# A change to a kernel

A Trainium2 kernel in raw Bass. Each change is traced through the code before it is run; then its result is given, and at the end why.

## The inputs

The reference program's inputs, by name, type and shape:

~~~text
x: float32 [6250, 256]
src: int32 [206250]
dst: int32 [206250]
L0_gnn_Wq: float32 [256, 25]
L0_gnn_bq: float32 [25]
L0_gnn_Wk: float32 [256, 25]
L0_gnn_bk: float32 [25]
L0_mix_Wq: float32 [256, 256]
L0_mix_bq: float32 [256]
L0_mix_Wk: float32 [256, 256]
L0_mix_bk: float32 [256]
L0_mix_Wv: float32 [256, 256]
L0_mix_bv: float32 [256]
L0_mix_Wo: float32 [256, 256]
L0_mix_bo: float32 [256]
L0_mix_W1: float32 [256, 1024]
L0_mix_b1: float32 [1024]
L0_mix_W2: float32 [1024, 256]
L0_mix_b2: float32 [256]
L0_mix_ln1_g: float32 [256]
L0_mix_ln1_b: float32 [256]
L0_mix_ln2_g: float32 [256]
L0_mix_ln2_b: float32 [256]
L0_ffn_router_w: float32 [8, 256]
L0_ffn_w1: float32 [8, 256, 256]
L0_ffn_b1: float32 [8, 256]
L0_ffn_w2: float32 [8, 256, 256]
L0_ffn_b2: float32 [8, 256]
~~~

## The kernel

This version passes the check below. Parts that the changes do not touch are left out, as marked.

~~~python
from contextlib import ExitStack
import numpy as np
import concourse.bass as bass
from concourse import mybir
F32 = mybir.dt.float32
BF16 = mybir.dt.bfloat16
I32 = mybir.dt.int32
U32 = mybir.dt.uint32
ALU = mybir.AluOpType
ACT = mybir.ActivationFunctionType
AX = mybir.AxisListType
P = 128
NODES, D = 6250, 256
NB = (NODES + P - 1) // P
# ... lines 15 to 18 left out
NT = TPP * P
CH = 36
GT = 6
NG = CH // GT
PT = 4
NP = CH // PT
RING = 3
SM = 25
ROW = 284
C1, CQ, CW = D, D + 1, D + 1 + SM
AGG = D + 1
HEADS, HD = 8, 32
FF = 1024
FC = FF // P
EXP = 8
EPS = 1e-5
D_CHAIN = 61
BIG = float(2.0 ** 100)
FAR = 1 << 14
R_BO, R_G1, R_B1, R_G2, R_B2, R_F2 = [D * i for i in range(6)]
R_END = 6 * D
R_BK, R_BV, R_BQK = 0, D, 2 * D
# ... lines 41 to 48 stand in the diff
def chain_of(eng, signal, step, fence=None):
    semaphore, per = signal
    count = [0]
    def tick(ins):
        count[0] += 1
        ins.then_inc(semaphore, 1)
        return count[0]
    def wait(n=None):
        eng.wait_ge(semaphore, at(signal, step, count[0] if n is None else n))
    def link(ins, hold=False):
        tick(ins)
        wait()
        if hold:
            fence()
    def close():
        assert count[0] == per, (count[0], per)
    return tick, wait, link, close
def graph_block(nc, xpad, src_t, dst_t, dst_n, rowvec, firstvec, colvec, wqk, wq, wkv, wo, w1, w2, rw, ew1, ew2, eb2, out):
    ctx = ExitStack()
    with ctx:
        def sb(name, shape, dt=F32):
            return ctx.enter_context(nc.sbuf_tensor(name, shape, dt))
        def ps(name, shape, dt=F32):
            return ctx.enter_context(nc.psum_tensor(name, shape, dt))
        def sem(name):
            return ctx.enter_context(nc.semaphore(name))
        def sig(name, per=1):
            return sem(name), per
# ... lines 77 to 82 left out
        xall = flat[:, 0:NB * D].rearrange("p (b d) -> p b d", d=D)
        o = NB * D
        t_max, t_min, t_idx, t_tmp = [flat[:, o + i * NT:o + (i + 1) * NT] for i in range(4)]
        farm = sb("far_mask", [P, 2, CH, P], BF16)
        onehot = sb("onehot_t", [P, CH, P], BF16)
        wgt = sb("weights", [P, RING * PT, P])
        mx = sb("max_partial", [P, GT, P])
        mxr = sb("max_rows", [P, P])
# ... lines 91 to 98 stand in the diff
        own = sb("own_rows", [P, 2, ROW])
        acc = sb("aggregate", [P, 2, AGG])
        shift2 = sb("shift_parts", [P, 2], BF16)
        sm = sb("softmax_cols", [P, 2, 8])
        iota_b = sb("iota_b", [P, P], BF16)
# ... lines 104 to 119 left out
        rv = sb("row_vectors", [P, R_END])
# ... lines 121 to 138 left out
        xt = sb("xn_t", [P, 2, P])
        qm = sb("q_min", [P, 2, P])
        den = sb("attn_den", [P, 2, HEADS])
        att = sb("attn", [P, D])
        rowsum = sb("block_rows", [P, 4, D])
        y1, x1, xr, xm = [rowsum[:, i, :] for i in range(4)]
# ... lines 145 to 148 left out
        hex_ = hff[:, :, :].rearrange("p (a b c) n -> p a b c n", a=2, b=2)
        res = sb("result", [P, D])
        lns = sb("ln_small", [P, 3, 12])
        rt = sb("router", [P, 4, EXP])
        rts = sb("router_small", [P, 8])
        ridx = sb("router_idx", [P, 8], U32)
        ct = sb("combine_t", [EXP, P])
        iota8 = sb("iota8", [P, EXP])
        rl = sb("inv_sum", [P, 1])
        b_t = [ps(f"bank_t{i}", [P, GT, P], BF16) for i in range(2)]
        b_s = ps("bank_scores", [P, 512])
# ... lines 160 to 165 stand in the diff
        kva_ps = b_a[:, 0:2 * (P + 1)].rearrange("p (c n) -> p c n", c=2)
        s_wload, s_xload, s_dn = sem("weights_loaded"), sem("x_loaded"), sem("dst_tiles_loaded")
        s_const = sem("constants_ready")
        s_pool = sem("pool_constants_ready")
        s_rng_w, s_rng_r, s_trng = sem("tile_range_stored"), sem("tile_range_loaded"), sem("tile_range_ready")
        s_blk, s_blk_w, s_ctl = sem("block_range_ready"), sem("block_range_stored"), sem("control_loaded")
        s_set = sem("dve_setup_chain")
        s_kvz, s_kvm = sem("kv_zeroed"), sem("kv_blocks_ready")
        f_xn, f_tr, f_xt, f_kv = sig("f_xn_ready"), sig("f_transposed"), sig("f_xt_ready"), sig("f_kv_ready")
        f_km, f_ke, f_kphi, f_acc = sig("f_kmin_ready"), sig("f_kexp_ready"), sig("f_kphi_ready"), sig("f_kv_added")
        f_qkb, f_q, f_row = sig("f_qk_biased"), sig("f_q_ready"), sig("f_row_ready")
        f_st = [sem("f_rows_stored0"), sem("f_rows_stored1")]
# ... lines 178 to 187 stand in the diff
                "ke": sig(f"{tag}_keys_spread", NG),
                "ku": sig(f"{tag}_keys_used", NG),
                "mx": sig(f"{tag}_max_rows_ready"),
                "mt": sig(f"{tag}_max_transposed"),
                "sh": sig(f"{tag}_shift_ready"),
                "me": sig(f"{tag}_shift_spread"),
                "eb": sig(f"{tag}_exp_bias_ready"),
                "es": sig(f"{tag}_old_scale_ready"),
# ... lines 196 to 202 stand in the diff
        v_meet = sem("v_engines_meet")
        s_fence = sem("wait_carried")
        d_x = [sem("d_x_loaded0"), sem("d_x_loaded1")]
        d_out = sem("d_out_stored")
        (d_t1, d_xt, d_q, d_qm, d_qe, d_qphi, d_at, d_att, d_t2, d_attT, d_o, d_x1, d_t3, d_x1T) = [
            sig("d_" + n) for n in ("xn_transposed", "xn_t_ready", "q_ready", "qmin_ready", "qexp_ready", "qphi_ready",
                                    "attn_ready", "attn_normed", "attn_transposed", "attn_t_ready", "wo_ready",
                                    "x1_ready", "x1_transposed", "x1_t_ready")]
        d_f1, d_h, d_f2, d_xm, d_t4, d_xmT = [
            sig("d_" + n, k) for n, k in (("ff1_ready", 2), ("relu_ready", 2), ("ff2_ready", 1), ("xm_ready", 1),
                                          ("xm_transposed", 1), ("xm_t_ready", 1))]
        d_lg, d_nm, d_re, d_cb, d_ct, d_ctT, d_cb2 = [
            sig("d_" + n) for n in ("logits_ready", "logit_max_ready", "router_exp_ready", "combine_ready",
                                    "combine_transposed", "combine_t_ready", "combine_b2_ready")]
        d_eh, d_eg, d_ey, d_eu = [sig("d_" + n, EXP // 2) for n in ("expert_h_ready", "expert_gelu_ready",
# ... lines 218 to 223 stand in the diff
            first(0, 0, 0)
            with eng.Fori(0, (NB - 1) // 2) as i:
                step(i * 2 + 1, 1, i)
                step(i * 2 + 2, 0, i + 1)
            last(NB, 1, (NB - 1) // 2)
        def pipeline(eng, front, step, last):
            front(0, 0, 0)
            step(0, 0, 0, dense=False)
# ... lines 232 to 239 stand in the diff
                for p in parts:
                    if stage in p:
                        p[stage]()
        def further_chunks(eng, block, body, counter):
            more = eng.value_load(ctl[0:1, bass.ds(block + P, 1)], min_val=0, max_val=NT // CH)
            with eng.If(more > 0):
                with eng.Fori(0, more) as c:
                    k = eng.snap(counter, min_val=0, max_val=NB * NT // CH)
# ... lines 248 to 257 left out
        def _(sp):
# ... lines 259 to 271 left out
            def store_rows(b, par, h):
                sp.wait_ge(f_row[0], at(f_row, b))
                fence(sp)
                sp.dma_start(table[bass.ds(b * P, P), :], nrow[:, par, :]).then_inc(f_st[par], 16)
                sp.dma_start(knode[bass.ds(b * P, P), :], krow[:, par, :]).then_inc(f_st[par], 16)
            loop_steps(sp, store_rows, store_rows, lambda *a: None)
            sp.wait_ge(f_st[0], 32 * ((NB + 1) // 2))
            sp.wait_ge(f_st[1], 32 * (NB // 2))
# ... lines 280 to 296 stand in the diff
                    sp.wait_ge(M["agg"][0], at(M["agg"], s - 2))
                    fence(sp)
                sp.dma_start(own[:, par, :], table[bass.ds(s * P, P), :]).then_inc(M["own"][par], 16)
            def load_x(b, par):
                sp.dma_start(xd[:, par, 0, :], xpad[bass.ds(b * P, P), :]).then_inc(d_x[par], 16)
# ... lines 302 to 327 stand in the diff
                step(i * 2 + 2, 0)
            step(NB - 2, 1, ahead=False)
            step(NB - 1, 0, ahead=False, nxt=False)
            store(NB - 1)
            sp.wait_ge(d_out, 16 * NB)
        @block.gpsimd
        def _(pool):
            nc.gpsimd.iota(iota_i[:, :], pattern=[[1, NT]], base=0, channel_multiplier=0).then_inc(s_pool, 1)
            nc.gpsimd.iota(coli[:, 0:1], pattern=[[0, 1]], base=0, channel_multiplier=P).then_inc(s_pool, 1)
            nc.gpsimd.memset(identf[:, :], 0.0).then_inc(s_pool, 1)
            pool.wait_ge(s_pool, 3)
            nc.gpsimd.affine_select(out=identf[:, :], in_=identf[:, :], compare_op=ALU.not_equal, fill=1.0, base=0,
                                    pattern=[[-1, P]], channel_multiplier=1).then_inc(s_pool, 1)
            counter = pool.alloc_register("v_count_pool")
            pool.reg_mov(counter, 0)
            pool.wait_ge(s_ctl, 16)
# ... lines 344 to 386 stand in the diff
                             (rv, rowvec.broadcast_to([P, R_END])), (cv, colvec),
                             (s_wq, wq), (s_wo, wo), (s_w1, w1), (s_w2, w2), (s_rw, rw), (s_e1, ew1), (s_e2, ew2),
                             (s_eb2, eb2)):
                full = tuple(slice(None) for _ in dst.shape)
                act.dma_start(dst[full], src).then_inc(s_wload, 16)
# ... lines 392 to 406 left out
            def onehots(s, G, g):
                act.wait_ge(G["tr"][0], at(G["tr"], s, g + 1))
                nc.scalar.activation(onehot[:, g * GT:(g + 1) * GT, :], b_t[g % 2][:, :, :], ACT.Identity,
                                     bias=1.0, scale=1.0 / BIG).then_inc(G["oh"][0], 1)
            def weights(s, par, G, q, first=False):
                if q == 0:
                    act.wait_ge(G["eb"][0], at(G["eb"], s))
                    nc.scalar.activation(sm[:, par, 5:6], sm[:, par, 4:5], ACT.Exp).then_inc(G["es"][0], 1)
# ... lines 415 to 427 left out
            def dense_parts(b):
                def evac(dst, src, ready, done):
                    act.wait_ge(ready[0], at(ready, b))
                    nc.scalar.activation(dst, src, ACT.Copy).then_inc(done[0], 1)
                def phi():
                    act.wait_ge(d_qm[0], at(d_qm, b))
                    nc.scalar.activation(flat2(qm), flat2(qm), ACT.Exp).then_inc(d_qe[0], 1)
                def relu(half):
                    act.wait_ge(d_f1[0], at(d_f1, b, half + 1))
                    for m in range(4 * half, 4 * half + 4):
                        ins = nc.scalar.activation(hff[:, m, :], b_d[1 + half][:, m % 4 * P:(m % 4 + 1) * P], ACT.Relu,
                                                   bias=cv[:, V_FB1 + m:V_FB1 + m + 1])
                    ins.then_inc(d_h[0], 1)
                def router():
                    act.wait_ge(d_nm[0], at(d_nm, b))
                    nc.scalar.activation(rt[:, 0, :], b_d[0][:, 0:EXP], ACT.Exp, bias=rts[:, 0:1],
                                         accum_out=rts[:, 1:2]).then_inc(d_re[0], 1)
                def gelu(p):
                    act.wait_ge(d_eh[0], at(d_eh, b, p + 1))
                    for e in range(2):
                        for m in range(2):
                            c = V_EB1 + (2 * p + e) * 2 + m
                            ins = nc.scalar.activation(hex_[:, p % 2, e, m, :],
                                                       b_d[1 + p % 2][:, (2 * e + m) * P:(2 * e + m + 1) * P],
                                                       ACT.Gelu, bias=cv[:, c:c + 1])
                    ins.then_inc(d_eg[0], 1)
                turned = lambda ready, done: (lambda: evac(flat2(xt), b_d[0][:, 0:D], ready, done))
                return {
                    "xt": turned(d_t1, d_xt), "q": phi, "attT": turned(d_t2, d_attT), "x1T": turned(d_t3, d_x1T),
                    "f1a": lambda: relu(0), "f1b": lambda: relu(1), "xmT": turned(d_t4, d_xmT), "lg": router,
                    "h0": lambda: gelu(0), "h1": lambda: gelu(1), "h2": lambda: gelu(2), "h3": lambda: gelu(3),
                    "cT": lambda: evac(ct[:, :], b_m[0:EXP, 256:256 + P], d_ct, d_ctT),
                }
            def more(s, par):
                def body(k, c):
                    for g in range(NG):
                        onehots(k, V, g)
# ... lines 465 to 471 stand in the diff
            pipeline(act, lambda s, par, h: in_order(front_parts(s)), step, lambda b, par, h: in_order(dense_parts(b)))
        @block.tensor
        def _(pe):
            pe.wait_ge(s_const, 1)
            pe.matmul(b_a[:, 0:2 * (P + 1)], zero[:, 0:P], zero, start=True, stop=False, skip_group_check=True)
# ... lines 477 to 503 left out
            def turn_mask(s, par, G, g):
                pe.wait_ge(G["far"][0], at(G["far"], s, g + 1))
# ... lines 506 to 518 left out
            def turn_max(s, G):
                pe.wait_ge(G["mx"][0], at(G["mx"], s))
                pe.transpose(b_m[:, 0:P], mxr[:, :], identf[:, :]).then_inc(G["mt"][0], 1)
            def spread_max(s, G):
# ... lines 523 to 525 left out
                ins.then_inc(G["me"][0], 1)
            def front_parts(f, par, h):
                def first_keys():
                    pe.wait_ge(M["key"][par], h * 16 + 16)
                    keys(f, par, M, 0)
                parts = {f"t{g}": (lambda g=g: turn_mask(f, par, M, g)) for g in range(NG)}
# ... lines 532 to 534 left out
            def aggregate(s, par, G, q):
                pe.wait_ge(G["w"][0], at(G["w"], s, q + 1))
                for j in range(q * PT, (q + 1) * PT):
                    ins = pe.matmul(b_a[:, 0:AGG], wgt[:, j % (RING * PT), :], rows[:, par, j, 0:AGG],
                                    start=(j == 0), stop=(j == CH - 1))
                ins.then_inc(G["wu"][0], 1)
            def aggregate_parts(s, par, first):
                def first_group():
                    if not first:
                        pe.wait_ge(M["agg"][0], at(M["agg"], s - 1))
                    aggregate(s, par, M, 0)
# ... lines 546 to 552 stand in the diff
                        ins = pe.transpose(b_d[0][:, c * P:(c + 1) * P], src[:, c * P:(c + 1) * P], identf[:, :])
                    ins.then_inc(done[0], 1)
                def p_t1():
                    if not (isinstance(b, int) and b == 0):
                        pe.wait_ge(d_eu[0], at(d_eu, b - 1))
# ... lines 558 to 601 left out
                def hidden(p):
                    if p >= 2:
                        pe.wait_ge(d_eg[0], at(d_eg, b, p - 1))
                    for e in range(2):
                        for m in range(2):
                            for c in range(2):
                                ins = pe.matmul(b_d[1 + p % 2][:, (2 * e + m) * P:(2 * e + m + 1) * P],
                                                s_e1[:, 2 * p + e, c, m * P:(m + 1) * P], xt[:, c, :],
                                                start=(c == 0), stop=(c == 1))
                    ins.then_inc(d_eh[0], 1)
                def outputs(p):
# ... lines 613 to 623 stand in the diff
                    pe.wait_ge(d_cb[0], at(d_cb, b))
                    pe.transpose(b_m[0:EXP, 256:256 + P], rt[:, 1, :], identf[:, :]).then_inc(d_ct[0], 1)
                def p_b2():
                    pe.wait_ge(d_ctT[0], at(d_ctT, b))
                    pe.matmul(b_m[:, 256:512], ct[:, :], s_eb2[:, :], start=True, stop=True).then_inc(d_cb2[0], 1)
                parts = {f"h{p}": (lambda p=p: hidden(p)) for p in range(EXP // 2)}
                parts.update({f"y{p}": (lambda p=p: outputs(p)) for p in range(EXP // 2)})
# ... lines 631 to 634 left out
            def more(s, par):
                def body(k, c):
                    for g in range(NG):
                        turn_mask(k, par, V, g)
                        if g >= 1:
                            keys(k, par, V, g - 1)
                    keys(k, par, V, NG - 1)
                    turn_max(k, V)
                    spread_max(k, V)
# ... lines 644 to 655 stand in the diff
            _, _, link, _ = chain_of(dve, (s_set, 0), 0)
            v.memset(zero, 0.0).then_inc(s_const, 1)
            link(v.memset(nrow[:, :, :], 0.0))
# ... lines 659 to 666 stand in the diff
            dve.wait_ge(s_pool, 4)
            v.tensor_copy(iota_b[:, :], iota_i[:, 0:P])
            v.tensor_copy(iota8[:, :], iota_i[:, 0:EXP])
            v.tensor_copy(identb[:, :], identf[:, :])
            v.tensor_copy(t_idx, iota_i[:, :])
            v.tensor_scalar(cols[:, 0:1], coli[:, 0:1], 1.0, None, ALU.mult)
            v.tensor_scalar(cols[:, 1:2], coli[:, 0:1], float(P - 1), None, ALU.add)
# ... lines 674 to 692 left out
            mean, var, rstd, nmr, t1, t2 = [lnm[:, i, :] for i in range(6)]
# ... lines 694 to 712 left out
            def f_norm(b, par, h, first=False):
                if not (isinstance(b, int) and b == 0) and not first:
                    dve.wait_ge(f_st[par], h * 32)
                v.tensor_scalar(nrow[:, par, 0:D], xall[:, b, :], rstd[:, bass.ds(b, 1)], nmr[:, bass.ds(b, 1)],
                                ALU.mult, ALU.add).then_inc(f_xn[0], 1)
            def f_rest(b, par):
                tick, wait, link, close = chain_of(dve, f_chain, b)
# ... lines 720 to 734 left out
                v.tensor_reduce(nrow[:, par, CW:CW + 1], qkp[:, :], AX.X, ALU.add).then_inc(f_row[0], 1)
# ... lines 736 to 743 left out
            dve.wait_ge(f_acc[0], at(f_acc, NB - 1))
# ... lines 745 to 747 left out
                    v.tensor_copy(kvm[r, c, r], kva_ps[r, c, r])
                    ins = v.tensor_copy(kvm[r, c, P + q:P + q + 1], kva_ps[r, c, P:P + 1])
            ins.then_inc(s_kvm, 1)
# ... lines 751 to 779 stand in the diff
                        rows[:, par, g * GT:(g + 1) * GT, CQ:CQ + SM].unsqueeze(2).broadcast_to([P, GT, 3, SM]),
                        ALU.mult).then_inc(G["ku"][0], 1)
                    dve.wait_ge(G["ku"][0], at(G["ku"], s, g + 1))
                    link(v.tensor_reduce(score[:, g * GT:(g + 1) * GT], prod[:, :, :], AX.X, ALU.add))
                    for j in range(g * GT, (g + 1) * GT):
                        k = j % GT
# ... lines 786 to 791 left out
                def greatest():
                    wait()
                    v.tensor_reduce(mxr[:, :], mx[:, :, :].rearrange("p k n -> p n k"), AX.X, ALU.max).then_inc(G["mx"][0], 1)
                def shift():
                    if own_loaded is not None:
                        dve.wait_ge(own_loaded, h * 16 + 16)
                    dve.wait_ge(G["mt"][0], at(G["mt"], s))
# ... lines 799 to 805 left out
                    tick(v.tensor_tensor(c(4), start_cols, c(3), ALU.subtract))
                def bias():
                    dve.wait_ge(G["me"][0], at(G["me"], s))
                    spread = b_m[:, P:P + 2 * CH].rearrange("p (j a) -> p j a", a=2)
                    link(v.tensor_tensor(ebias[:, par, :], score[:, :], spread[:, :, 0], ALU.subtract))
                    v.tensor_tensor(ebias[:, par, :], ebias[:, par, :], spread[:, :, 1], ALU.subtract).then_inc(G["eb"][0], 1)
# ... lines 812 to 839 stand in the diff
                link(v.bn_stats(s6, src), hold=True)
                link(v.bn_aggr(lns[:, k, 6:8], s6))
                x = lns[:, k, 7:8]
                link(v.tensor_scalar(x, x, 2.0 ** 26, EPS * 2.0 ** 26, ALU.mult, ALU.add))
                link(v.tensor_scalar(r.bitcast(I32), x.bitcast(I32), -0.5, float(0x5f3759df - 2 ** 31), ALU.mult, ALU.add))
                for factor in (1.0, 2.0, 16.0):
                    link(v.tensor_scalar(t, r, r, x, ALU.mult, ALU.mult))
                    link(v.scalar_tensor_tensor(r, t, -3.0 * factor * factor, r, ALU.add, ALU.mult))
                ins = v.tensor_scalar(dst, src, lns[:, k, 6:7], r, ALU.subtract, ALU.mult)
                if g is not None:
                    link(ins)
# ... lines 851 to 857 stand in the diff
                    next(mask, None)
                    wait()
                    if hold:
                        fence(dve)
# ... lines 862 to 867 left out
                def q_phi():
                    dve.wait_ge(d_qe[0], at(d_qe, b))
                    for m in range(2):
                        ins = v.scalar_tensor_tensor(qm[:, m, :], b_d[1][:, m * P:(m + 1) * P], bq1[:, m:m + 1], qm[:, m, :],
                                                     ALU.add, ALU.max)
                    ins.then_inc(d_qphi[0], 1)
# ... lines 874 to 885 stand in the diff
                                              den[:, 1, 4 * c:4 * c + 4].unsqueeze(2).broadcast_to([P, 4, HD]), ALU.mult)
# ... lines 887 to 894 stand in the diff
                    link(v.scalar_tensor_tensor(xr, acc[:, par, 0:D], rl[:, 0:1], xd[:, par, 0, :], ALU.mult, ALU.add))
                def norm_2_3():
                    dve.wait_ge(d_f2[0], at(d_f2, b))
                    link_mask(v.tensor_tensor(y1, b_d[0][:, 0:D], y1, ALU.add))
# ... lines 899 to 906 stand in the diff
                    dve.wait_ge(d_lg[0], at(d_lg, b))
# ... lines 908 to 925 stand in the diff
                    if p == 3 and not (isinstance(b, int) and b == 0):
                        dve.wait_ge(d_out, b * 16)
# ... lines 928 to 934 stand in the diff
                    dve.wait_ge(d_eu[0], at(d_eu, b, p + 1))
                    if p == 3:
                        close()
                def add_b2():
                    dve.wait_ge(d_cb2[0], at(d_cb2, b))
                    link(v.tensor_tensor(xr, b_m[:, 256:512], xr, ALU.add))
                parts = {f"y{p}": (lambda p=p: add_experts(p)) for p in range(EXP // 2)}
# ... lines 942 to 973 stand in the diff
    g = {k: np.asarray(a) for k, a in inputs.items()}
    halves = lambda w: np.ascontiguousarray(w.reshape(w.shape[0] // P, P, -1).transpose(1, 0, 2))
    column = lambda a: a.reshape(-1, P).T
    edges = np.full(NT * P - EDGES, FAR, g["dst"].dtype)
    dst = np.concatenate([g["dst"], edges])
# ... lines 979 to 1008 left out
~~~

## The check

Each version is built for the chip and then run in the instruction-level simulator with its race detector on. The run must end, and the outputs must be finite and agree with the reference within bounds. A version can fail by a data race, a semaphore race, a deadlock, NaN or inf, wrong values, a read of memory that it has not written, or a refusal by the build. The simulator fills memory that was never written with NaN and refuses most reads of bytes that still belong to an earlier tile. The race detector takes semaphore waits and drains, with what follows from them, as order. Queue order serves between TensorE's matmuls and transposes, except in the row-tile case below; on another engine it does not order a compute instruction's write after an earlier compute instruction's read, whatever the distance. It also counts as data races, when nothing orders them, two engines on one PSUM bank and 32-partition quadrant, reads included; two matmuls from different row tiles of one tiling mode into one bank and quadrant; and two Pool instructions in which different Q7 cores both read or both write the same 16 partitions, the cores being counted from each operand's start partition. A wait on an engine's compute instruction covers its earlier compute instructions. Most reads of SBUF or PSUM bytes last written under another tensor's name are refused, padding included.

## Change 1, to the kernel above

~~~diff
--- before.py
+++ after.py
@@ -41,8 +41,8 @@
 F_END = R_BQK + 2 * SM
 V_BQ, V_FB1, V_EB1 = 0, 2, 2 + FC
 V_END = V_EB1 + 2 * EXP
-ORDER = """xt q w0 qphi att w1 a0 w2 w3 attT a1 w4 a2 o w5 a3 w6 a4 w7 a5 x1T t0 f1a f1b t1 f2 w8 a6 a7 a8 t2 k0 mg t3
-           xmT lg h0 k1 rt t4 h1 cT y0 k2 h2 cb2 t5 y1 k3 h3 k4 y2 k5 mx mt y3 me""".split()
+ORDER = """xt t0 w0 q t1 w1 qphi att k0 a0 w2 attT k1 a1 w3 o w4 t2 a2 w5 a3 w6 a4 w7 x1T f1a f1b k2 t3 f2 a5 w8 a6 a7 a8
+           k3 t4 mg xmT lg h0 rt k4 h1 t5 cT y0 h2 cb2 k5 y1 mx h3 mt y2 me y3""".split()
 def at(signal, step, n=None):
     _, per = signal
     return step * per + (per if n is None else n)
@@ -91,8 +91,8 @@
         prod = sb("score_products", [P, GT, 3 * SM])
         score = sb("scores", [P, CH])
         ebias = sb("exp_bias", [P, 2, CH])
-        src_i = sb("src_idx", [P, 2, CH], I32)
-        dst_i = sb("dst_idx", [P, 2, CH], I32)
+        src_i = sb("src_idx", [P, 3, CH], I32)
+        dst_i = sb("dst_idx", [P, 3, CH], I32)
         dloc = sb("dst_local", [P, CH])
         base = sb("block_base", [P, 2])
         kcur = sb("block_keys", [P, 2, 3 * SM], BF16)
@@ -160,6 +160,7 @@
         b_m = ps("bank_max", [P, 512])
         b_a = ps("bank_agg", [P, 512])
         b_d = [ps(f"bank_d{i}", [P, 512]) for i in range(3)]
+        b_y = [b_d[0], b_a]
         tr_ps = [b_s, b_m]
         kv_ps = [b_d[0], b_d[1]]
         qk_ps = [b_d[2][:, 0:2 * SM], b_d[2][:, 64:64 + 2 * SM]]
@@ -178,10 +179,10 @@
         f_chain = sig("f_dve_chain", 7)
         def graph_signals(tag):
             return {
-                "idx": [sem(f"{tag}_edges_loaded{i}") for i in range(2)],
+                "idx": [sem(f"{tag}_edges_loaded{i}") for i in range(3)],
                 "key": [sem(f"{tag}_keys_loaded{i}") for i in range(2)],
                 "own": [sem(f"{tag}_own_loaded{i}") for i in range(2)],
-                "gat": [[sem(f"{tag}_rows_gathered{i}_{g}") for g in range(NG)] for i in range(2)],
+                "gat": [[sem(f"{tag}_rows_gathered{i}_{g}") for g in range(NG)] for i in range(3)],
                 "far": sig(f"{tag}_far_mask_ready", NG),
                 "tr": sig(f"{tag}_mask_transposed", NG),
                 "oh": sig(f"{tag}_onehot_ready", NG),
@@ -196,7 +197,8 @@
                 "w": sig(f"{tag}_weights_ready", NP),
                 "wu": sig(f"{tag}_weights_used", NP),
                 "agg": sig(f"{tag}_aggregate_ready"),
-                "chain": sig(f"{tag}_dve_chain", 2 * NG + 8),
+                "chain": sig(f"{tag}_dve_chain", 2 * NG + 7),
+                "loc": sig(f"{tag}_dst_local_ready", 2),
             }
         M = graph_signals("m")
         V = graph_signals("v")
@@ -218,6 +220,7 @@
                                                                    "expert_y_ready", "expert_y_used")]
         d_chain = sig("d_dve_chain", D_CHAIN)
         b_sig = sig("block_base_moved")
+        v_again = sig("v_dst_local_restored")
         def fence(eng):
             eng.sem_inc(s_fence, 1)
         def loop_steps(eng, first, step, last):
@@ -232,8 +235,8 @@
             with eng.Fori(0, (NB - 3) // 2) as i:
                 step(i * 2 + 1, 1, i)
                 step(i * 2 + 2, 0, i + 1)
-            step(NB - 2, 1, (NB - 3) // 2)
-            step(NB - 1, 0, (NB - 1) // 2, after=False)
+            step(NB - 2, 1, (NB - 3) // 2, masks_ahead=False)
+            step(NB - 1, 0, (NB - 1) // 2, after=False, masks_ahead=False)
             last(NB - 1, 0, (NB - 1) // 2)
         def in_order(*parts):
             for stage in ORDER:
@@ -280,17 +283,18 @@
             sp.wait_ge(s_ctl, 16)
             counter = sp.alloc_register("v_count_sp")
             sp.reg_mov(counter, 0)
-            def load_edges(s, par, G, extra=0):
+            def load_edges(s, place, G, extra=0):
                 lo = sp.value_load(ctl[0:1, bass.ds(s, 1)], min_val=0, max_val=EDGES // P)
                 tile = nc.s_assert_within(lo + extra, 0, NT - CH, skip_runtime_bounds_check_because=(
                     "a chunk starts at one of its block's tiles, before the padding"))
-                sp.dma_start(src_i[:, par, :], src_t[:, bass.ds(tile, CH)]).then_inc(G["idx"][par], 16)
-                sp.dma_start(dst_i[:, par, :], dst_t[:, bass.ds(tile, CH)]).then_inc(G["idx"][par], 16)
+                sp.dma_start(src_i[:, place, :], src_t[:, bass.ds(tile, CH)]).then_inc(G["idx"][place], 16)
+                sp.dma_start(dst_i[:, place, :], dst_t[:, bass.ds(tile, CH)]).then_inc(G["idx"][place], 16)
             def load(s, par, first=False):
                 if not first:
                     sp.wait_ge(M["eb"][0], at(M["eb"], s - 2))
                     fence(sp)
                 load_edges(s, par, M)
+            def load_keys(s, par):
                 sp.dma_start(kcur[:, par, :], knode[bass.ds(s * P, P), :]).then_inc(M["key"][par], 16)
             def load_own(s, par, first=False):
                 if not first:
@@ -302,26 +306,30 @@
                 sp.dma_start(xd[:, par, 1, :], table[bass.ds(b * P, P), 0:D]).then_inc(d_x[par], 16)
             def more(s, par):
                 def body(k, c):
-                    load_edges(s, par, V, (c + 1) * CH)
+                    load_edges(s, 2, V, (c + 1) * CH)
                 further_chunks(sp, s, body, counter)
             def store(b):
                 sp.wait_ge(d_eu[0], at(d_eu, b))
                 fence(sp)
                 sp.dma_start(out[bass.ds(b * P, P), :], res[:, :]).then_inc(d_out, 16)
             def step(s, par, ahead=True, nxt=True):
+                if ahead:
+                    load(s + 2, par)
                 more(s, par)
                 if ahead:
-                    load(s + 2, par)
+                    load_keys(s + 2, par)
                     load_own(s + 2, par)
                 store(s - 1)
                 if nxt:
                     load_x(s + 1, 1 - par)
             for s in range(2):
                 load(s, s, True)
+                load_keys(s, s)
                 load_own(s, s, True)
                 load_x(s, s)
+            load(2, 0)
             more(0, 0)
-            load(2, 0)
+            load_keys(2, 0)
             load_own(2, 0)
             with sp.Fori(0, (NB - 3) // 2) as i:
                 step(i * 2 + 1, 1)
@@ -344,43 +352,39 @@
             pool.wait_ge(f_st[0], 32 * ((NB + 1) // 2))
             pool.wait_ge(f_st[1], 32 * (NB // 2))
             pool.wait_ge(s_blk, 1)
-            def gather_chunk(par, G, free=None):
+            def gather_chunk(par, place, G, free=None):
                 for g in range(NG):
                     if free is not None:
                         free((g * GT + GT + PT - 1) // PT)
                     for j in range(g * GT, (g + 1) * GT):
                         nc.gpsimd.indirect_dma_start(
                             out=rows[:, par, j, :], out_offset=None, in_=table,
-                            in_offset=bass.IndirectOffsetOnAxis(ap=src_i[:, par, j:j + 1], axis=0),
-                        ).then_inc(G["gat"][par][g], 16)
+                            in_offset=bass.IndirectOffsetOnAxis(ap=src_i[:, place, j:j + 1], axis=0),
+                        ).then_inc(G["gat"][place][g], 16)
             def gather(s, par, h, first=False):
                 pool.wait_ge(M["idx"][par], h * 32 + 32)
                 fence(pool)
                 def free(q):
                     pool.wait_ge(M["wu"][0], at(M["wu"], s - 2, q))
                     fence(pool)
-                gather_chunk(par, M, None if first else free)
-            def more(s, par, vh):
+                gather_chunk(par, par, M, None if first else free)
+            def more(s, par):
                 def body(k, c):
-                    pool.wait_ge(V["idx"][par], pool.snap(vh[par], min_val=0, max_val=1 << 20) * 32 + 32)
+                    pool.wait_ge(V["idx"][2], k * 32 + 32)
                     fence(pool)
-                    gather_chunk(par, V)
-                    pool.reg_add(vh[par], vh[par], 1)
+                    gather_chunk(par, 2, V)
                 further_chunks(pool, s, body, counter)
-            vh = [pool.alloc_register(f"v_half_pool{i}") for i in range(2)]
-            pool.reg_mov(vh[0], 0)
-            pool.reg_mov(vh[1], 0)
             gather(0, 0, 0, True)
             gather(1, 1, 0, True)
             with pool.Fori(0, (NB - 3) // 2) as i:
-                more(i * 2, 0, vh)
+                more(i * 2, 0)
                 gather(i * 2 + 2, 0, i + 1)
-                more(i * 2 + 1, 1, vh)
+                more(i * 2 + 1, 1)
                 gather(i * 2 + 3, 1, i + 1)
-            more(NB - 3, 0, vh)
+            more(NB - 3, 0)
             gather(NB - 1, 0, (NB - 1) // 2)
-            more(NB - 2, 1, vh)
-            more(NB - 1, 0, vh)
+            more(NB - 2, 1)
+            more(NB - 1, 0)
         @block.scalar
         def _(act):
             for dst, src in ((s_wqk, wqk), (s_wkv, wkv), (fv, firstvec.broadcast_to([P, F_END])),
@@ -465,7 +469,7 @@
                     for q in range(NP):
                         weights(k, par, V, q, first=True)
                 further_chunks(act, s, body, counter)
-            def step(s, par, h, dense=True, after=True):
+            def step(s, par, h, dense=True, after=True, masks_ahead=True):
                 in_order(weight_parts(s, par, not dense), dense_parts(s - 1) if dense else {},
                          front_parts(s + 1) if after else {})
                 more(s, par)
@@ -546,7 +550,7 @@
                 parts = {f"a{q}": (lambda q=q: aggregate(s, par, M, q)) for q in range(1, NP)}
                 parts["a0"] = first_group
                 return parts
-            def dense_parts(b, par, h):
+            def dense_parts(b, par, h, merged):
                 def transpose2(src, ready, done):
                     pe.wait_ge(*ready)
                     for c in range(2):
@@ -613,11 +617,13 @@
                     pe.wait_ge(d_eg[0], at(d_eg, b, p + 1))
                     if p == 0:
                         pe.wait_ge(d_re[0], at(d_re, b))
+                    elif p == 1:
+                        pe.wait_ge(M["agg"][0], at(M["agg"], merged))
                     else:
-                        pe.wait_ge(d_eu[0], at(d_eu, b, p))
+                        pe.wait_ge(d_eu[0], at(d_eu, b, p - 1))
                     for e in range(2):
                         for m in range(2):
-                            ins = pe.matmul(b_d[0][:, e * D:(e + 1) * D], hex_[:, p % 2, e, m, :],
+                            ins = pe.matmul(b_y[p % 2][:, e * D:(e + 1) * D], hex_[:, p % 2, e, m, :],
                                             s_e2[:, 2 * p + e, m, :], start=(m == 0), stop=(m == 1))
                     ins.then_inc(d_ey[0], 1)
                 def p_ct():
@@ -644,12 +650,13 @@
                     for q in range(NP):
                         aggregate(k, par, V, q)
                 further_chunks(pe, s, body, counter)
-            def step(s, par, h, dense=True, after=True):
-                in_order(aggregate_parts(s, par, not dense), dense_parts(s - 1, 1 - par, h if par == 1 else h - 1) if dense else {},
+            def step(s, par, h, dense=True, after=True, masks_ahead=True):
+                in_order(aggregate_parts(s, par, not dense),
+                         dense_parts(s - 1, 1 - par, h if par == 1 else h - 1, s) if dense else {},
                          front_parts(s + 1, 1 - par, h + 1 if par == 1 else h) if after else {})
                 more(s, par)
             pipeline(pe, lambda s, par, h: in_order(front_parts(s, par, h)), step,
-                     lambda b, par, h: in_order(dense_parts(b, par, h)))
+                     lambda b, par, h: in_order(dense_parts(b, par, h, b)))
         @block.vector
         def _(dve):
             v = nc.vector
@@ -659,8 +666,7 @@
             v.memset(nrow[:, :, C1:C1 + 1], 1.0)
             v.memset(vaug[:, :, :, P:P + 1], 1.0)
             v.memset(kvm[:, :, :], 0.0)
-            v.memset(base[:, 0:1], 0.0)
-            v.memset(base[:, 1:2], float(P))
+            v.memset(base[:, :], 0.0)
             dve.wait_ge(s_dn, 16)
             v.tensor_reduce(t_tmp[:, 0:TPP], dn[:, :, :], AX.X, ALU.max).then_inc(s_trng, 1)
             v.tensor_reduce(t_tmp[:, TPP:2 * TPP], dn[:, :, :], AX.X, ALU.min).then_inc(s_trng, 1)
@@ -751,29 +757,35 @@
             dve.wait_ge(s_kvm, 1)
             counter = dve.alloc_register("v_count_dve")
             dve.reg_mov(counter, 0)
-            vh = [dve.alloc_register(f"v_half_dve{i}") for i in range(2)]
-            dve.reg_mov(vh[0], 0)
-            dve.reg_mov(vh[1], 0)
             dve.wait_ge(s_ctl, 16)
-            def masks(s, par, G):
+            def masks(s, par, place, seen, G, replaced=None):
+                _, _, link, close = chain_of(dve, G["loc"], s)
+                dve.wait_ge(G["idx"][place], seen)
+                if G is M and not (isinstance(s, int) and s == 0):
+                    dve.wait_ge(M["far"][0], at(M["far"], s - 1))
+                b = 0 if G is M else 1
+                link(v.tensor_scalar(dloc[:, :], dst_i[:, place, :], base[:, b:b + 1], None, ALU.subtract))
+                link(v.tensor_scalar(base[:, b:b + 1], base[:, b:b + 1], float(P) if G is M else 0.0, None, ALU.add))
+                close()
                 for g in range(NG):
+                    if replaced is not None:
+                        dve.wait_ge(M["w"][0], at(M["w"], replaced, (g * GT + GT + PT - 1) // PT))
                     for j in range(g * GT, (g + 1) * GT):
-                        ins = v.tensor_scalar(farm[:, par, j, :], iota_b[:, :], dloc[:, j:j + 1], -BIG,
-                                              ALU.not_equal, ALU.mult)
+                        ins = one_mask(par, j)
                         if j == (g + 1) * GT - 1:
                             ins.then_inc(G["far"][0], 1)
                         yield
-            def graph_front(s, par, h, G, start_cols, own_loaded=None, first=True):
+            def one_mask(par, j):
+                return v.tensor_scalar(farm[:, par, j, :], iota_b[:, :], dloc[:, j:j + 1], -BIG, ALU.not_equal, ALU.mult)
+            def finish(mask):
+                for _ in mask:
+                    pass
+            def graph_front(s, par, place, h, G, start_cols, own_loaded=None):
                 tick, wait, link, close = chain_of(dve, G["chain"], s)
                 c = lambda i: sm[:, par, i:i + 1]
-                def local():
-                    dve.wait_ge(G["idx"][par], h * 32 + 32)
-                    link(v.tensor_scalar(dloc[:, :], dst_i[:, par, :], base[:, par:par + 1], None, ALU.subtract))
-                    if not first:
-                        dve.wait_ge(G["w"][0], at(G["w"], s - 2))
                 def scores(g):
                     dve.wait_ge(G["ke"][0], at(G["ke"], s, g + 1))
-                    dve.wait_ge(G["gat"][par][g], h * (GT * 16) + GT * 16)
+                    dve.wait_ge(G["gat"][place][g], h * (GT * 16) + GT * 16)
                     v.tensor_tensor(
                         prod[:, :, :].rearrange("p t (a k) -> p t a k", a=3),
                         b_s[:, 0:GT * 3 * SM].rearrange("p (t a k) -> p t a k", t=GT, a=3),
@@ -812,28 +824,30 @@
                     close()
                 parts = {f"k{g}": (lambda g=g: scores(g)) for g in range(NG)}
                 parts.update({"mx": greatest, "mt": shift, "me": bias})
-                return local, masks(s, par, G), parts
+                return parts
             def graph_merge(s, par, G, old):
                 dve.wait_ge(G["wu"][0], at(G["wu"], s))
                 dve.wait_ge(G["es"][0], at(G["es"], s))
                 v.tensor_copy(sm[:, par, 6:7], sm[:, par, 3:4])
                 v.scalar_tensor_tensor(acc[:, par, :], old, sm[:, par, 5:6], b_a[:, 0:AGG], ALU.mult,
                                        ALU.add).then_inc(G["agg"][0], 1)
-            def front(s, par, h, first):
-                return graph_front(s, par, h, M, own[:, par, CW:CW + 1], M["own"][par], first)
-            def more(s, par):
+            def front(s, par, h):
+                return graph_front(s, par, par, h, M, own[:, par, CW:CW + 1], M["own"][par])
+            def more(s, par, restore):
                 def body(k, c):
-                    hv = dve.snap(vh[par], min_val=0, max_val=1 << 20)
-                    local, mask, parts = graph_front(k, par, hv, V, sm[:, par, 6:7])
-                    local()
-                    for _ in mask:
-                        pass
-                    in_order(parts)
+                    finish(masks(k, par, 2, k * 32 + 32, V))
+                    in_order(graph_front(k, par, 2, k, V, sm[:, par, 6:7]))
                     graph_merge(k, par, V, acc[:, par, :])
-                    dve.reg_add(vh[par], vh[par], 1)
+                    if restore:
+                        dve.wait_ge(V["agg"][0], at(V["agg"], k))
+                        v.tensor_scalar(dloc[:, :], dst_i[:, par, :], base[:, 1:2], -2.0 * P, ALU.subtract,
+                                        ALU.add).then_inc(v_again[0], 1)
+                        dve.wait_ge(v_again[0], at(v_again, k))
+                        for j in range(CH):
+                            one_mask(par, j)
                 further_chunks(dve, s, body, counter)
                 dve.wait_ge(M["agg"][0], at(M["agg"], s))
-                v.tensor_scalar(base[:, par:par + 1], base[:, par:par + 1], float(2 * P), None, ALU.add).then_inc(b_sig[0], 1)
+                v.tensor_scalar(base[:, 1:2], base[:, 1:2], float(P), None, ALU.add).then_inc(b_sig[0], 1)
                 dve.wait_ge(b_sig[0], at(b_sig, s))
             def layer_norm(link, dst, src, k, g=None, bias=None):
                 s6, r, t = lns[:, k, 0:6], lns[:, k, 8:9], lns[:, k, 9:10]
@@ -851,7 +865,7 @@
                     link(v.tensor_tensor(dst, dst, g, ALU.mult))
                     ins = v.tensor_tensor(dst, dst, bias, ALU.add)
                 return ins
-            def dense_parts(b, par, h, local, mask):
+            def dense_parts(b, par, h, mask):
                 tick, wait, link, close = chain_of(dve, d_chain, b, lambda: fence(dve))
                 def link_mask(ins, hold=False):
                     tick(ins)
@@ -874,12 +888,11 @@
                     dve.wait_ge(d_x[par], h * 32 + 32)
                     tick(v.tensor_tensor(y1, xd[:, par, 1, :], rv[:, R_BO:R_BO + D], ALU.add))
                 def attention():
-                    local()
                     dve.wait_ge(d_at[0], at(d_at, b))
                     num = b_d[2][:, 0:2 * (P + 4)].rearrange("p (c n) -> p c n", c=2)
-                    link_mask(v.tensor_scalar(den[:, 0, :].rearrange("p (c h) -> p c h", c=2), num[:, :, P:P + 4], 1e-6,
-                                              None, ALU.add))
-                    link_mask(v.reciprocal(den[:, 1, :], den[:, 0, :]))
+                    link(v.tensor_scalar(den[:, 0, :].rearrange("p (c h) -> p c h", c=2), num[:, :, P:P + 4], 1e-6,
+                                         None, ALU.add))
+                    link(v.reciprocal(den[:, 1, :], den[:, 0, :]))
                     for c in range(2):
                         ins = v.tensor_tensor(att[:, c * P:(c + 1) * P].rearrange("p (h d) -> p h d", h=4),
                                               num[:, c, 0:P].rearrange("p (h d) -> p h d", h=4),
@@ -887,8 +900,8 @@
                     ins.then_inc(d_att[0], 1)
                 def norm_1():
                     dve.wait_ge(d_o[0], at(d_o, b))
-                    link_mask(v.tensor_tensor(y1, b_d[1][:, 0:D], y1, ALU.add))
-                    layer_norm(link_mask, x1, y1, 0, rv[:, R_G1:R_G1 + D], rv[:, R_B1:R_B1 + D]).then_inc(d_x1[0], 1)
+                    link(v.tensor_tensor(y1, b_d[1][:, 0:D], y1, ALU.add))
+                    layer_norm(link, x1, y1, 0, rv[:, R_G1:R_G1 + D], rv[:, R_B1:R_B1 + D]).then_inc(d_x1[0], 1)
                     dve.wait_ge(d_x1[0], at(d_x1, b))
                     tick(v.tensor_tensor(y1, x1, rv[:, R_F2:R_F2 + D], ALU.add))
                     link(v.reciprocal(rl[:, :], acc[:, par, D:D + 1]))
@@ -899,8 +912,6 @@
                     link_mask(layer_norm(link_mask, x1, y1, 1, rv[:, R_G2:R_G2 + D], rv[:, R_B2:R_B2 + D]))
                     link_mask(v.tensor_tensor(xr, xr, x1, ALU.add))
                     layer_norm(link_mask, xm, xr, 2).then_inc(d_xm[0], 1)
-                    for _ in mask:
-                        pass
                     dve.wait_ge(d_xm[0], at(d_xm, b))
                     tick(v.tensor_tensor(xr, xr, xm, ALU.add))
                 def logits():
@@ -908,18 +919,19 @@
                     v.tensor_reduce(rts[:, 0:1], b_d[0][:, 0:EXP], AX.X, ALU.max, negate=True).then_inc(d_nm[0], 1)
                 def router():
                     dve.wait_ge(d_re[0], at(d_re, b))
-                    link(v.reciprocal(rts[:, 2:3], rts[:, 1:2]))
-                    link(v.tensor_scalar(rt[:, 2, :], rt[:, 0, :], rts[:, 2:3], None, ALU.mult), hold=True)
-                    link(v.max(rt[:, 3, :], rt[:, 2, :]), hold=True)
+                    link_mask(v.reciprocal(rts[:, 2:3], rts[:, 1:2]))
+                    link_mask(v.tensor_scalar(rt[:, 2, :], rt[:, 0, :], rts[:, 2:3], None, ALU.mult), hold=True)
+                    link_mask(v.max(rt[:, 3, :], rt[:, 2, :]), hold=True)
                     tick(v.max_index(ridx[:, :], rt[:, 3, :], rt[:, 2, :]))
-                    link(v.tensor_tensor(rts[:, 3:4], rt[:, 3, 0:1], rt[:, 3, 1:2], ALU.add))
-                    link(v.tensor_scalar(rts[:, 3:4], rts[:, 3:4], 1e-12, None, ALU.max))
-                    link(v.reciprocal(rts[:, 4:5], rts[:, 3:4]))
-                    link(v.tensor_scalar(rt[:, 3, 0:2], rt[:, 3, 0:2], rts[:, 4:5], None, ALU.mult))
-                    link(v.tensor_copy(rts[:, 5:7], ridx[:, 0:2]))
+                    link_mask(v.tensor_tensor(rts[:, 3:4], rt[:, 3, 0:1], rt[:, 3, 1:2], ALU.add))
+                    link_mask(v.tensor_scalar(rts[:, 3:4], rts[:, 3:4], 1e-12, None, ALU.max))
+                    link_mask(v.reciprocal(rts[:, 4:5], rts[:, 3:4]))
+                    link_mask(v.tensor_scalar(rt[:, 3, 0:2], rt[:, 3, 0:2], rts[:, 4:5], None, ALU.mult))
+                    link_mask(v.tensor_copy(rts[:, 5:7], ridx[:, 0:2]))
                     tick(v.tensor_scalar(rt[:, 0, :], iota8[:, :], rts[:, 5:6], rt[:, 3, 0:1], ALU.is_equal, ALU.mult))
-                    link(v.tensor_scalar(rt[:, 2, :], iota8[:, :], rts[:, 6:7], rt[:, 3, 1:2], ALU.is_equal, ALU.mult))
+                    link_mask(v.tensor_scalar(rt[:, 2, :], iota8[:, :], rts[:, 6:7], rt[:, 3, 1:2], ALU.is_equal, ALU.mult))
                     v.tensor_tensor(rt[:, 1, :], rt[:, 0, :], rt[:, 2, :], ALU.add).then_inc(d_cb[0], 1)
+                    finish(mask)
                     dve.wait_ge(d_cb[0], at(d_cb, b))
                 def add_experts(p):
                     dve.wait_ge(d_ey[0], at(d_ey, b, p + 1))
@@ -928,7 +940,7 @@
                     for e in range(2):
                         i = 2 * p + e
                         dst = res[:, :] if i == EXP - 1 else xr
-                        ins = v.scalar_tensor_tensor(dst, b_d[0][:, e * D:(e + 1) * D], rt[:, 1, i:i + 1], xr, ALU.mult, ALU.add)
+                        ins = v.scalar_tensor_tensor(dst, b_y[p % 2][:, e * D:(e + 1) * D], rt[:, 1, i:i + 1], xr, ALU.mult, ALU.add)
                         if e == 0:
                             link(ins)
                     ins.then_inc(d_eu[0], 1)
@@ -942,32 +954,21 @@
                 parts.update({"q": q_min, "qphi": q_phi, "att": attention, "o": norm_1, "f2": norm_2_3, "lg": logits,
                               "rt": router, "cb2": add_b2})
                 return parts
-            def no_mask():
-                return (lambda: None), iter(()), {}
-            def all_masks(local, mask):
-                local()
-                for _ in mask:
-                    pass
             def front_alone(s, par, h):
-                local, mask, parts = front(s, par, h, True)
-                all_masks(local, mask)
-                in_order(parts)
-            def step(s, par, h, dense=True, after=True):
-                if after:
-                    local, mask, scores = front(s + 1, 1 - par, h + 1 if par == 1 else h, not dense)
+                finish(masks(0, 0, 0, 32, M))
+                finish(masks(1, 1, 1, 32, M))
+                in_order(front(s, par, h))
+            def step(s, par, h, dense=True, after=True, masks_ahead=True):
+                ahead = masks(s + 2, par, par, (h + 2) * 32, M, s) if masks_ahead else iter(())
+                merge = {"mg": lambda: graph_merge(s, par, M, own[:, par, 0:AGG])}
+                scores = front(s + 1, 1 - par, h + 1 if par == 1 else h) if after else {}
+                if dense:
+                    in_order(dense_parts(s - 1, 1 - par, h if par == 1 else h - 1, ahead), merge, scores)
                 else:
-                    local, mask, scores = no_mask()
-                merge = {"mg": lambda: graph_merge(s, par, M, own[:, par, 0:AGG])}
-                if dense:
-                    in_order(dense_parts(s - 1, 1 - par, h if par == 1 else h - 1, local, mask), merge, scores)
-                else:
-                    all_masks(local, mask)
                     in_order(merge, scores)
-                more(s, par)
-            def last(b, par, h):
-                local, mask, _ = no_mask()
-                in_order(dense_parts(b, par, h, local, mask))
-            pipeline(dve, front_alone, step, last)
+                    finish(ahead)
+                more(s, par, masks_ahead)
+            pipeline(dve, front_alone, step, lambda b, par, h: in_order(dense_parts(b, par, h, iter(()))))
 def kernel(**inputs):
     import concourse.bacc as bacc
     from concourse.bass_utils import run_bass_kernel_spmd
~~~

### Trace

1. Hunks in order.
   - ORDER moves the t, k and y stages.
   - src_i/dst_i get 3 places, adding 288 bytes per partition.
   - b_y = [b_d[0], b_a].
   - idx and gat get 3 entries, chain loses one tick, and loc (per 2) and v_again are new.
   - The pipeline gains masks_ahead.
   - SP loads edges before more() and keys after it; V uses place 2.
   - Pool uses place 2 and k, dropping vh.
   - ACT and PE step signatures change; PE outputs alternate banks with new waits.
   - DVE: base splits into an M column and a V column, masks run two blocks ahead, more() restores them, link_mask moves from att/o to rt, and add_experts reads b_y.

2. ORDER is compared as a set: w0-w8, a0-a8, t0-t5, k0-k5, y0-y3, h0-h3 and all the dense names are present once.
   - With RING 3, w3 needs a0, w5 needs a2, w8 needs a5. The string has "a0 w2 attT k1 a1 w3", "a2 w5", "a5 w8". Each a_q follows w_q. No cycle arises.

3. idx counts.
   - Step(0,0,0) asks masks(2) for (0+2)*32=64; place 0 got load(0) and load(2), each 2*16, so 64.
   - Step 1 (h=0) wants 64 for block 3. Step 2 (h=1) wants 96 for block 4. Step 46 (h=23) wants 800 for block 48, the 25th even block, 25*32=800.
   - Does SP provide them in time? `load(s + 2, par)` now precedes more(s) and waits only for M eb(s), set in DVE step s-1. It does.

4. Does load(s+2) overwrite src_i or dst_i still in use? M eb(s) follows the gat waits of all groups, so the gathers have read src_i. The DVE read of dst_i for s is waited by the loc link. V uses place 2, so nothing else reads `par` in more(s) except the restore, which wants block s+2's data. load_keys follows the same SP wait as before.

5. base.
   - Column 0 gives 0, 128, 256 for masks 0, 1, 2, and s*128 in general.
   - Column 1 is s*128 during more(s), V adds 0.0, and more() ends with +P.
   - The restore computes dst - s*128 - 256, which is block s+2's local index. Values match.
   - v_again counts k+1 at chunk k; restores stop only at steps 47 and 48, after which nobody waits on it.

6. Farm slot reuse.
   - masks(s+2) write farm[:, par] that ACT weights(s) read. Waits are w counts 2, 3, 5, 6, 8, 9 for groups 0 to 5, covering tiles 6g..6g+5 by multiples of 4 (8, 12, 20, 24, 32, 36).
   - PE transposes of s and DVE score reads precede eb(s), hence w(s).
   - Deadlock? norm_2_3 emits about 25 masks, reaching group 4, which needs w7, ahead of f2 in ORDER. Group 5 starts in rt and needs w8, which needs a5, both placed before rt. No cycle.

7. dloc reuse. M masks wait for far(s-1) before rewriting dloc. After a restore, the 36 one_mask reads are followed by the base update and `dve.wait_ge(b_sig[0], at(b_sig, s))`, which covers earlier DVE instructions. At a V chunk's start, step 0 has finish(ahead) directly before more(0); an order from mask reads to the V write of dloc depends on further_chunks' left-out lines.

8. Restored masks against PE.
   - M far(s+2) was already counted in step s, so in step s+1 `turn_mask` passes its far wait at once. ORDER puts t0 right after xt, before q and qphi carry any DVE progress to PE. The restore's one_mask calls have no increment.
   - What orders these writes before PE's transpose? Only the end of further_chunks, with v_meet ("v_engines_meet"), which is partly left out.
   - The printed code shows V gathers into rows[par] without a free wait, and V load_edges with no wait for a previous chunk's readers, so all engines must meet around a chunk. If that meeting carries a drain, the masks have landed. If it is a bare sequencer increment, the Trainium skill's PSUM page says it does not signal completion, and this is a data race. The deciding lines are unseen.

9. V masks also overwrite farm[par] holding the s+2 masks. PE reads block s+2's masks only in step s+1, after its more(s), so no early reader exists. Before the restore, `dve.wait_ge(V["agg"][0], at(V["agg"], k))` follows wu, hence w, hence ACT's reads.

10. onehot: ACT's t0 now precedes w0, which used to wait eb. PE spread_max of the previous block reads onehot. ACT waits tr(s+2,1), a later PE instruction, which covers it.

11. b_y banks.
    - y0 uses b_d[0] and y1 uses b_a after M agg(merged); DVE mg comes before y1 and a8 before mg.
    - y2 waits d_eu(b,1), so y0 was consumed. y3 waits d_eu(b,2), so y1 was consumed.
    - Next step's a0 writes b_a after DVE read y3: p_t1 waits d_eu(b-1) in full. In step 1 no earlier experts used b_a.
    - V aggregates come behind V w, which follows later DVE instructions. For last, merged=48 and agg(48) is signalled.
    - Each output is 512 fp32, one bank, as before.

12. hex_ parity: gelu(2) writes slot 0 after eh of h2, which PE issues after y0; h3 comes after y1. The wait covers the earlier matmul reads.

13. b_m: cb2 is read by DVE before mx; turn_max waits mx; spread_max waits the shift; DVE reads at me, and the next ct waits d_cb. No two engines overlap.

14. Chains: the M chain loses only local's link, 2*NG+8 to 2*NG+7. Dense ticks are unchanged since link and link_mask each tick once, and y3 remains the last with close(). loc makes two ticks and closes at 2.

15. Pool waits V idx[2] at k*32+32 with two 16-increments per chunk; V gat[2][g] has 96 per chunk and DVE waits k*96+96. The printed names give roughly 150 semaphores.

16. Weighing. Counts, banks, bases and order agree. The riskiest access is PE's t0 read of restored farm masks, closed only by the engines' meeting in further_chunks. The visible V buffer reuse already leans on that meeting, so completion cover there is likely but not shown. The forecast is a pass, with a data race as the alternative.

Verdict before the run: it passes the check (chance of passing: 69 in 100).

### Result

The version passed the check.

## Why change 1 passed

A near version failed with a data race:

~~~text
RaceCondition: Single-core race (core 0)
WRITE(dst_local) without proper synchronization with prior op READ(dst_local) which is DVE instruction #808, but this WRITE is only synchronized with DVE instructions through #807.
Prior Instruction I-6548 : DVE TensorScalarPtr wait:S[m_dst_local_ready]>=2 out=[dt.bfloat16@far_mask_set:[[9216, 128], [1, 128]]] in=[dt.bfloat16@iota_b_set:[[128, 128], [1, 128]], dt.float32@dst_local_set:[[36, 128], [1, 1]], -1267650600228229400000000000000] op0=AluOpType.not_equal reverse0=False op1=AluOpType.mult reverse1=False apply_transpose=False is_tensor_scalar_addr=False is_scalar_tensor_tensor=False is_tensor_tensor_scan=False negate_second_output=False 
[cut]
~~~

From that version to this one:

~~~diff
--- before.py
+++ after.py
@@ -762,4 +762,6 @@
                 _, _, link, close = chain_of(dve, G["loc"], s)
                 dve.wait_ge(G["idx"][place], seen)
+                if G is M and not (isinstance(s, int) and s == 0):
+                    dve.wait_ge(M["far"][0], at(M["far"], s - 1))
                 b = 0 if G is M else 1
                 link(v.tensor_scalar(dloc[:, :], dst_i[:, place, :], base[:, b:b + 1], None, ALU.subtract))
~~~

The easiest place to break is `dloc`, a single buffer that every call of `masks` rewrites. `front_alone` now runs `finish(masks(0, 0, 0, 32, M))` directly before `finish(masks(1, 1, 1, 32, M))`. Block 0's 36 mask instructions read `dloc`, and block 1's first `tensor_scalar` writes it. By the task's rule, DVE queue order does not order a write after an earlier read.

The near version lacks only `dve.wait_ge(M["far"][0], at(M["far"], s - 1))`. Its message names that hazard: the prior operation writes `far_mask_set`, reads `dst_local_set` and carries `m_dst_local_ready` >= 2, while the later write is synchronised only through #807. Two is the `loc` count after block 0, so #808 is likely block 0's first mask and #807 likely the `base` update that its `link` waits on. The writer itself is not printed; block 1's `dloc` write is the likely one.

With the line, block 1 waits for `far` = 6, raised by the last mask of group 5; a wait on it covers the earlier masks. Block 2 waits for 12. After restored masks, which raise no `far`, the `b_sig` wait at the end of `more` covers the reads. For V chunks the guard `G is M` skips the line, and part of the order there rests on left-out lines.

The trace in hindsight. The deciding step is 7: "M masks wait for far(s-1) before rewriting dloc", together with the `b_sig` wait after a restore. It closed the hazard that the near run shows, though in one sentence and without running blocks 0 and 1; step 16 ranked the restored `farm` masks as riskier instead.

Steps 7 and 8 rested on left-out lines of `further_chunks`. Step 7 left open the V write of `dloc` after `finish(ahead)`, and did not take up a second chunk of one block, whose write follows the restore's 36 reads. The pass settles these only for the simulator and the chunks that the test runs; it settles nothing about the chip. Step 15's estimate of roughly 150 semaphores recounts to 149 from the printed names.

To carry over. When a producer of a single-buffered column set is moved so that two calls can run back to back on DVE, check that the second call's write comes after an explicit drain behind the first call's last reader, or waits on a semaphore raised by that reader, by a later DVE compute instruction, or by another engine after its own wait on one of these, not merely by the write that fed it.
